# A change to a kernel

A Trainium2 kernel in raw Bass. Each change is traced through the code before it is run; then its result is given, and at the end why.

## The inputs

From the reference program:

~~~python
kernel_name = 'mk_adaln_d1_jaxref_r8_5775f3'
_drawn_inputs = setup_inputs
def setup_inputs(seed: int=0):
    np.random.seed(seed)
    _w = jnp.asarray
    def _L0_attn_setup():
        import jax, jax.numpy as jnp
        import numpy as np
        DT = 1.0
        N_HEAD = 16
        key = jax.random.key(seed)
        ks = jax.random.split(key, 10)
        B, T, D = (2, 256, 128)
        s = 1.0 / np.sqrt(D)
        return {'x': jax.random.normal(ks[0], (B, T, D), dtype=jnp.float32), 'Wq': jax.random.uniform(ks[1], (D, D), jnp.float32, -s, s), 'bq': jnp.zeros((D,), jnp.float32), 'Wk': jax.random.uniform(ks[2], (D, D), jnp.float32, -s, s), 'bk': jnp.zeros((D,), jnp.float32), 'Wv': jax.random.uniform(ks[3], (D, D), jnp.float32, -s, s), 'bv': jnp.zeros((D,), jnp.float32), 'Wo': jax.random.uniform(ks[4], (D, D), jnp.float32, -s, s), 'bo': jnp.zeros((D,), jnp.float32), 'alpha': jnp.float32(0.01)}
    _L0_attn_in = _L0_attn_setup()
    def _L0_ffn_setup():
        import jax, jax.numpy as jnp
        import numpy as np
        B, S, D = (2, 256, 128)
        E, K, F = (16, 2, 64)
        FS = 128
        key = jax.random.key(seed)
        ks = jax.random.split(key, 8)
        def w(k, shape, fan_in):
            return jax.random.normal(k, shape, jnp.float32) / np.sqrt(fan_in).astype(np.float32)
        return {'x': jax.random.normal(ks[0], (B, S, D), jnp.float32), 'Wr': w(ks[1], (D, E), D), 'Wg': w(ks[2], (E, D, F), D), 'Wu': w(ks[3], (E, D, F), D), 'Wd': w(ks[4], (E, F, D), F), 'Sg': w(ks[5], (D, FS), D), 'Su': w(ks[6], (D, FS), D), 'Sd': w(ks[7], (FS, D), FS)}
    _L0_ffn_in = _L0_ffn_setup()
    _L0_c = _w((lambda *s: np.random.randn(*s).astype(np.float32) * 0.05)(8, 128))
    _L0_wmod = _w((lambda *s: np.random.randn(*s).astype(np.float32) * 0.05)(128, 6 * 128) * 128 ** (-0.5))
    _d = {'L0_attn_x': _L0_attn_in['x'], 'L0_attn_Wq': _L0_attn_in['Wq'], 'L0_attn_bq': _L0_attn_in['bq'], 'L0_attn_Wk': _L0_attn_in['Wk'], 'L0_attn_bk': _L0_attn_in['bk'], 'L0_attn_Wv': _L0_attn_in['Wv'], 'L0_attn_bv': _L0_attn_in['bv'], 'L0_attn_Wo': _L0_attn_in['Wo'], 'L0_attn_bo': _L0_attn_in['bo'], 'L0_attn_alpha': _L0_attn_in['alpha'], 'L0_ffn_Wr': _L0_ffn_in['Wr'], 'L0_ffn_Wg': _L0_ffn_in['Wg'], 'L0_ffn_Wu': _L0_ffn_in['Wu'], 'L0_ffn_Wd': _L0_ffn_in['Wd'], 'L0_ffn_Sg': _L0_ffn_in['Sg'], 'L0_ffn_Su': _L0_ffn_in['Su'], 'L0_ffn_Sd': _L0_ffn_in['Sd'], 'L0_c': _L0_c, 'L0_wmod': _L0_wmod}
    _x0 = _d['L0_attn_x']
    _d['L0_attn_x'] = jax.random.normal(jax.random.fold_in(jax.random.key(seed), 1), (8, 256, 128), dtype=_x0.dtype)
    del _x0
    return _d
def setup_inputs(seed=0):
    import zlib
    import numpy as np
    out = dict(_drawn_inputs(seed))
    spreads = {'L0_attn_bq': (0.0, 0.8),
     'L0_attn_bk': (0.0, 0.8),
     'L0_attn_bv': (0.0, 0.564),
     'L0_attn_bo': (0.0, 0.313)}
    factors = {'L0_attn_Wq': 8.0,
     'L0_attn_Wk': 8.0,
     'L0_attn_Wv': 8.0,
     'L0_attn_Wo': 3.802,
     'L0_ffn_Wr': 3.323,
     'L0_ffn_Wg': 3.324,
     'L0_ffn_Wu': 3.144,
     'L0_ffn_Wd': 3.139}
    for name, (base, spread) in spreads.items():
        noise = np.random.default_rng([zlib.crc32(name.encode()), seed]).standard_normal(out[name].shape)
        drawn = base * np.exp(spread * noise) if base else spread * noise
        out[name] = jnp.asarray(drawn.astype(out[name].dtype))
    for name, factor in factors.items():
        out[name] = (out[name] * factor).astype(out[name].dtype)
    return out
~~~

## The kernel

This version passes the check below. Parts that the changes do not touch are left out, as marked.

~~~python
from contextlib import ExitStack
import numpy as np
import concourse.bass as bass
from concourse import mybir
F32 = mybir.dt.float32
F32R = mybir.dt.float32r
BF16 = mybir.dt.bfloat16
ALU = mybir.AluOpType
ACT = mybir.ActivationFunctionType
AX_X = mybir.AxisListType.X
P = 128
NB, SEQ, D = 8, 256, 128
HEADS, HD = 16, 8
E, FE, FS = 16, 64, 128
EPS = 1e-5
CHUNK = 512
NCHUNK = NB * SEQ // CHUNK
TT = CHUNK // P
BPC = CHUNK // SEQ
QUAD = 4
NG = HEADS // QUAD
STEPS = BPC * HEADS
QUADS = STEPS // QUAD
SLOTS = 4
# ... lines 25 to 27 left out
STACK = SLOTS * 16
PAIR = QUAD // 2
RING = 2 * QUAD
SB = QUAD
FR = 5
# ... lines 33 to 36 left out
Q_HI, Q_LO, K_LO, K_HI = range(4)
SLOT_BLOCKS = ((Q_HI, K_HI), (Q_HI, K_LO), (Q_LO, K_HI), (Q_LO, K_LO))
SPLITS = ((0, 5), (0, 6), (1, 0), (1, 2), (1, 4), (2, 0), (2, 2), (2, 4), (2, 6))
W_Q, W_K, W_V, W_O = range(4)
B_Q, B_K, B_V, B_O = range(4)
SA, CA1, SB_, CB1, GA, GB = range(6)
GA_IN, SB_IN, CB_IN, GB_IN = range(2, 6)
def build(nc, x, x_t, c_t, w_first, v_first, w_attn, vecs, alpha, w_r, w_gu, w_d, w_mod, lag, ident, out):
    x_v = x.rearrange("(n p) d -> p n d", p=P)
    cw_dram = nc.dram_tensor("cw_dram", [NCHUNK, E, CHUNK], F32)
    with ExitStack() as ctx:
        def sb(name, shape, dt=F32):
            return ctx.enter_context(nc.sbuf_tensor(name, shape, dt))
        def sem(name):
            return ctx.enter_context(nc.semaphore(name))
        id_f = sb("id_f", [P, P])
        decay = sb("decay", [P, BPC, SEQ])
        alpha_sb, nalpha = sb("alpha_sb", [P, 1]), sb("nalpha", [P, 1])
        wa_sb = sb("wa_sb", [P, 4, D])
        vec_sb = sb("vec_sb", [P, 4])
        wf_sb, vf_sb = sb("wf_sb", [P, 2, P]), sb("vf_sb", [P, 2, 3])
# ... lines 58 to 66 left out
        mod_t = sb("mod_t", [P, 6, NB])
# ... lines 68 to 75 left out
        xt = wgu_sb[:].rearrange("p u h d -> p (u h d)")[:, 0:NB * SEQ]
        xn, xn2 = sb("xn", [P, TT, D]), sb("xn2", [P, TT, D])
        nmean, nmr = sb("nmean", [P, TT]), sb("nmr", [P, TT])
        nmean2, nmr2 = sb("nmean2", [P, TT]), sb("nmr2", [P, TT])
        h_t, h2_t = sb("h_t", [P, CHUNK]), sb("h2_t", [P, CHUNK])
        h2_hi = sb("h2_hi", [P, NCHUNK, CHUNK], F32R)
        h2_lo = sb("h2_lo", [P, NCHUNK, CHUNK], F32R)
        qk = sb("qk", [P, 4, CHUNK], F32R)
        qk_st = sb("qk_st", [P, 2, NG, CHUNK], F32R)
        v_one = sb("v_one", [P, 2, TT * HEADS * VW + 16])
        sc = sb("sc", [P, RING, BPC, SEQ])
        mx = sb("mx", [P, RING, BPC])
        pr = sb("pr", [P, RING, BPC, SEQ])
        act = sc[:].rearrange("p n b k -> p n (b k)")
        gate_u = pr[:].rearrange("p n b k -> p n (b k)")
        o_t = sb("o_t", [P, 2, CHUNK])
        rsum = sb("rsum", [P, TT * QUAD, 2])
        attn = sb("attn", [P, TT * QUAD, 2, HD, 2])
        o_val, o_sum = sb("o_val", [P, CHUNK]), sb("o_sum", [P, CHUNK])
        attn_t = sb("attn_t", [P, CHUNK])
        lg = sb("lg", [P, TT, E + 8])
        top8 = sb("top8", [P, TT, 8])
        struck = sb("struck", [P, TT, E + 8])
        ex, rz, zs = sb("ex", [P, TT, E]), sb("rz", [P, TT]), sb("zs", [P, TT])
        cw = sb("cw", [P, TT, E])
        cw_t = sb("cw_t", [E, CHUNK])
        cwb = sb("cwb", [P, ROUTED, CHUNK])
        act_hi = sb("act_hi", [P, FR, CHUNK], F32R)
# ... lines 104 to 115 stand in the diff
            "cw_ok cwt_done cwt_ok cw_out "
# ... lines 117 to 122 stand in the diff
        s_out = sem("out_written")
        block = ctx.enter_context(nc.Block())
        def of_chunk(ap, c):
# ... lines 126 to 135 stand in the diff
            return ps_s[PAIR + n % PAIR]
        def seq_of(c, b):
            return xt[:, (c * BPC + b) * SEQ:(c * BPC + b + 1) * SEQ]
        def seq_cols(b):
            return slice(b * SEQ, b * SEQ + SEQ)
        @block.sync
        def _(sp):
            def load(ap, dram, done):
                sp.dma_start(ap, dram).then_inc(s[done], 16)
            load(x_all[:, 0:BPC, :], x_v[:, 0:BPC, :], "ld_x0")
            load(ct_sb[:], c_t, "ld_ct")
            load(wmod_sb[:, SA:CA1 + 1, :], w_mod[:, SA:CA1 + 1, :], "ld_mod")
            load(id_f[:], ident, "ld_id")
            load(x_all[:, BPC:TT, :], x_v[:, BPC:TT, :], "ld_x0b")
            load(wf_sb[:], w_first, "ld_first")
            load(decay[:], lag, "ld_decay")
            load(wmod_sb[:, GA_IN:, :], w_mod[:, GA_IN:, :], "ld_mod_b")
            load(wa_sb[:], w_attn, "ld_attn")
            load(x_all[:, TT:, :], x_v[:, TT:, :], "ld_x")
            def stack(c, g):
                if c:
                    if g == 0:
                        sp.wait_ge(s["qk_lo_ok"], c * 2 + 2)
                    sp.wait_ge(s["s_done"], (c - 1) * STEPS + 8 * g + 8)
# ... lines 160 to 170 stand in the diff
            def weights_in(c, u):
                if c:
                    sp.wait_ge(s["mul_done"], (c - 1) * ROUTED + u + 1)
                for k in range(2):
                    e = 2 * u + k
                    sp.dma_start(cwb[k * FE:k * FE + FE, u, :],
                                 cw_dram[c, e:e + 1, :].to_broadcast([FE, CHUNK])).then_inc(s_cwb[u], 16)
            def out_of(c):
                cols = slice(c * CHUNK, c * CHUNK + CHUNK)
                sp.dma_start(out[:, cols], xt[:, cols]).then_inc(s_out, 16)
            def move_rows(c, k):
                sp.wait_ge(s["ot_ok"], 2 * c + k + 1)
                if c:
                    sp.wait_ge(s["norm_ok"], c)
                sp.dma_start(o_sum[k:P:2, :], o_t[1 - k:P:2, k, :]).then_inc(s_sums[k], 16)
                sp.dma_start(o_val[k:P:2, :], o_t[k:P:2, k, :]).then_inc(s_vals[k], 16)
            for c in range(NCHUNK):
# ... lines 188 to 197 left out
                for k in {1: (0,), 2: (1,), NCHUNK - 1: (2, 3)}.get(c, ()):
                    sp.wait_ge(s["wlo_ok"], 2 * k + 2)
                    cols = slice(k * CHUNK, k * CHUNK + CHUNK)
                    sp.dma_start(xt[:, cols], x_t[:, cols]).then_inc(s_xt[k], 16)
            weights_out(0)
            sp.wait_ge(s["cw_out"], 16)
# ... lines 204 to 206 left out
            for c in range(NCHUNK):
                for u in range(ROUTED):
                    if c + 1 < NCHUNK:
                        if u == 0:
                            sp.wait_ge(s["cw_out"], 16 * (c + 2))
                        weights_in(c + 1, u)
                    if u == LAG_D + 2 and c:
                        sp.wait_ge(s["y_added"], c)
# ... lines 215 to 217 left out
            for b in range(BPC):
                cols = slice((NB - BPC + b) * SEQ, (NB - BPC + b + 1) * SEQ)
                sp.wait_ge(s["y_added"], NCHUNK + b)
                sp.dma_start(out[:, cols], xt[:, cols]).then_inc(s_out, 16)
            sp.wait_ge(s_out, 16 * (NCHUNK + 1))
        @block.gpsimd
        def _(pool):
# ... lines 225 to 227 left out
            def shift(c, mv_, nmean_, rstd_, nmr_, ready, mid, root, done):
                pool.wait_ge(s[ready], c + 1)
# ... lines 230 to 232 left out
                nc.gpsimd.tensor_tensor(nmr_[:], nmean_[:], rstd_[:], ALU.mult).then_inc(s[done], 1)
            def ln1_shift(c):
                shift(c, mv, nmean, rstd, nmr, "mv_ok", "nmean_ok", "rstd_ok", "nmr_ok")
            def ln2_shift(c):
                shift(c, mv2, nmean2, rstd2, nmr2, "mv2_ok", "nmean2_ok", "rstd2_ok", "nmr2_ok")
            def ln2_root(c):
                pool.wait_ge(s["mv2_ok"], c + 1)
                nc.gpsimd.tensor_scalar(var_e2[:], mv2[:, :, 1], 1.0, EPS, ALU.mult, ALU.add).then_inc(s["vare2_ok"], 1)
                pool.wait_ge(s["vare2_ok"], c + 1)
                nc.gpsimd.tensor_tensor(rstd2[:], var_e2[:], nhalf[:], ALU.pow).then_inc(s["rstd2_ok"], 1)
            def negdiff(i, q):
                for n in range(QUAD * q, QUAD * q + QUAD):
                    if i == 0 and n == 2 * QUAD:
                        ln1_shift(1)
                    if 0 < i < NCHUNK - 1 and n == QUAD + 1:
                        ln1_shift(i + 1)
                    if i and n == QUAD * (5 if i == NCHUNK - 1 else 7) + 1:
# ... lines 250 to 267 left out
            def root_first(tiles_, ready, mid, done):
                pool.wait_ge(s[ready], 1)
                nc.gpsimd.tensor_scalar(var_e[:, tiles_], mv[:, tiles_, 1], 1.0, EPS, ALU.mult, ALU.add).then_inc(s[mid], 1)
                pool.wait_ge(s[mid], 1)
                nc.gpsimd.tensor_tensor(rstd[:, tiles_], var_e[:, tiles_], nhalf[:, tiles_], ALU.pow).then_inc(s[done], 1)
# ... lines 273 to 283 left out
            pool.wait_ge(s["xn_ok"], 1)
# ... lines 285 to 287 left out
            for i in range(NCHUNK):
                for u in range(NU if i < NCHUNK - 1 else NU - 1):
                    pool.wait_ge(s["ahi_ok"], i * NU + u + 1)
                    nc.gpsimd.tensor_tensor(act_lo[:, (i * NU + u) % FR, :], act[:, (i * NU + u) % FR, :],
                                            act_hi[:, (i * NU + u) % FR, :].bitcast(F32), ALU.subtract).then_inc(s["alo_ok"], 1)
# ... lines 293 to 298 left out
        def _(act_e):
            def affine(dst, src, at, scale, bias):
                return nc.scalar.activation(dst, src, ACT.Identity, bias=bias[:, at:at + 1],
                                            scale=scale[:, at:at + 1])
            def h1(c):
                act_e.wait_ge(s["lnt_done"], c + 1)
# ... lines 305 to 307 left out
                last.then_inc(s["h_ok"], 1)
            def xn_of(c, rstd_, nmr_, dst, ready, done, tiles=range(TT)):
                act_e.wait_ge(s[ready], c + 1)
                for t in tiles:
                    last = nc.scalar.activation(dst[:, t, :], x_all[:, c * TT + t, :], ACT.Identity,
                                                bias=nmr_[:, t:t + 1], scale=rstd_[:, t:t + 1])
                if tiles[-1] == TT - 1:
                    last.then_inc(s[done], 1)
            def root_of(c, mv_, var_, rstd_, ready, mid, done):
                act_e.wait_ge(s[ready], c + 1)
                nc.scalar.activation(var_[:], mv_[:, :, 1], ACT.Ln, bias=eps[:, 0:1], scale=1.0).then_inc(s[mid], 1)
                act_e.wait_ge(s[mid], c + 1)
                nc.scalar.activation(rstd_[:], var_[:], ACT.Exp, scale=-0.5).then_inc(s[done], 1)
            def ln1_root(c):
                root_of(c, mv, var_e, rstd, "mv_ok", "vare_ok", "rstd_ok")
            def ln2_root(c):
                root_of(c, mv2, var_e2, rstd2, "mv2_ok", "vare2_ok", "rstd2_ok")
            def qk_hi_of(c, i, ps):
                act_e.wait_ge(s["qk_mm"], c * 2 + i + 1)
                if c and i == 0:
                    act_e.wait_ge(s_st[NG - 1], c * STACK)
                nc.scalar.activation(qk[:, (Q_HI, K_HI)[i], :], ps[:], ACT.Identity,
                                     bias=vec_sb[:, (B_Q, B_K)[i]:(B_Q, B_K)[i] + 1],
                                     scale=1.0).then_inc(s["qk_hi_ok"], 1)
            def v_take(c, ps):
                act_e.wait_ge(s["v_mm"], c + 1)
# ... lines 334 to 336 left out
                nc.scalar.activation(cells[:, :, VD:VD + 2 * HD:2], ps[:].rearrange("p (a d) -> p a d", d=HD),
                                     ACT.Copy).then_inc(s["v_ok"], 1)
            def out_t(c, k):
# ... lines 340 to 343 left out
                nc.scalar.activation(o_t[:, k, :], ps_o[:], ACT.Copy).then_inc(s["ot_ok"], 1)
            def exps(i, q, half):
                for n in range(QUAD * q + PAIR * half, QUAD * q + PAIR * half + PAIR):
                    act_e.wait_ge(s["t_done"], i * STEPS + n + 1)
                    if n % QUAD == 0 and (i or n >= RING):
                        act_e.wait_ge(s["pv_done"], i * QUADS + n // QUAD - 1)
                    nc.scalar.activation(pr[:, n % RING, :, :].rearrange("p a b -> p (a b)"), turn_bank(i, n)[:],
                                         ACT.Exp, scale=-1.0).then_inc(s["exp_done"], 1)
            def inverse_sums(c):
# ... lines 353 to 356 left out
                nc.scalar.activation(o_sum[:], o_sum[:], ACT.Exp, scale=-1.0).then_inc(s["rec_ok"], 1)
            def attn_take(c):
                act_e.wait_ge(s["at_done"], 1)
                nc.scalar.activation(attn_t[:], ps_m[:], ACT.Copy).then_inc(s["at_ok"], 1)
            def x2_take(c):
                act_e.wait_ge(s["rx_done"], c + 1)
                nc.scalar.activation(xs_of(c), ps_m[:].rearrange("p (t d) -> p t d", t=TT), ACT.Copy).then_inc(s["x2_ok"], 1)
            def h2(c):
# ... lines 365 to 367 left out
                for b in range(BPC):
                    last = affine(h2_t[:, seq_cols(b)], ps_m[:, seq_cols(b)], c * BPC + b,
                                  mod_t[:, CB1, :], mod_t[:, SB_, :])
# ... lines 371 to 374 left out
            def r_take(c):
# ... lines 376 to 378 left out
                nc.scalar.activation(lg[:, :, 0:E], ps_m[:, 0:TT * E].rearrange("p (t e) -> p t e", t=TT),
# ... lines 380 to 383 left out
            def weights_take(c):
                act_e.wait_ge(s["cwt_done"], c + 1)
                if c:
                    act_e.wait_ge(s["cw_out"], 16 * c)
                nc.scalar.activation(cw_t[:], ps_m[0:E, :], ACT.Copy).then_inc(s["cwt_ok"], 1)
            def split(k):
                if k == 0:
                    act_e.wait_ge(s["ld_ffn"], 48)
                nc.scalar.activation(wgu_hi[:, k, :, :], wgu_sb[:, k, :, :], ACT.Copy)
# ... lines 393 to 398 stand in the diff
                    x2_take(i - 1)
            def late(i, q):
                prev, nxt = i > 0, i < NCHUNK - 1
                if i == 0 and q == 1:
                    act_e.wait_ge(s["vone_ok"], 2)
# ... lines 404 to 410 stand in the diff
                if q == 0 and i > 1:
                    h2(i - 2)
                if q == 1 and prev:
                    out_t(i - 1, 1)
                if q == 1 and i > 1:
                    r_take(i - 2)
                if q == 2 and prev and nxt:
                    h1(i + 1)
                if q == 3 and nxt:
                    qk_hi_of(i + 1, 0, ps_m)
                if q == 6 and not nxt:
                    h2(i - 1)
                if q == 5 and nxt:
                    qk_hi_of(i + 1, 1, ps_m)
                if q == 4 and not nxt:
# ... lines 426 to 428 left out
                if q == 6 and nxt:
                    v_take(i + 1, ps_m)
                if q == (7 if nxt else 5) and i > 1:
                    weights_take(i - 2)
            def chunk(i):
                prev, nxt = i > 0, i < NCHUNK - 1
                for q in range(QUADS):
# ... lines 436 to 438 left out
                    elif prev:
# ... lines 440 to 443 left out
                    elif prev:
                        exps(i - 1, QUADS - 1, 1)
                    if q == 2 and prev:
# ... lines 447 to 449 left out
                    if q == 6 and not nxt:
                        h2_upper(i - 1)
                    if q == (7 if nxt else 5) and prev:
                        xn_of(i - 1, rstd2, nmr2, xn2, "nmr2_ok", "xn2_ok")
                    if q == 1 and prev and nxt:
                        xn_of(i + 1, rstd, nmr, xn, "nmr_ok", "xn_ok")
# ... lines 456 to 459 left out
            act_e.dma_start(vf_sb[:], v_first).then_inc(s["ld_vf"], 16)
            act_e.dma_start(alpha_sb[:], alpha.to_broadcast([P, 1])).then_inc(s["ld_decay"], 16)
            act_e.dma_start(vec_sb[:], vecs).then_inc(s["ld_attn"], 16)
            act_e.wait_ge(s["ld_ct"], 16)
            nc.scalar.activation(silu_c[:], ct_sb[:], ACT.Silu).then_inc(s["silu_ok"], 1)
            act_e.wait_ge(s["pool_init"], 1)
            act_e.wait_ge(s["eps_init"], 1)
            nc.scalar.preload_act_table_set("natural_log_exp_and_others")
# ... lines 468 to 480 stand in the diff
            act_e.wait_ge(s["nalpha_ok"], 1)
            nc.scalar.activation(decay[:], decay[:], ACT.Exp, scale=nalpha[:, 0:1]).then_inc(s["decay_raw"], 1)
# ... lines 483 to 491 stand in the diff
            r_take(NCHUNK - 2)
            exps(NCHUNK - 1, QUADS - 1, 1)
            router_exp(NCHUNK - 2)
            def upper(i, u):
                act_e.wait_ge(s["act_ok"], i * NU + u + 1)
                if i * NU + u >= FR:
                    act_e.wait_ge(s["down_done"], i * NU + u + 1 - FR)
                nc.scalar.activation(act_hi[:, (i * NU + u) % FR, :], act[:, (i * NU + u) % FR, :], ACT.Copy).then_inc(s["ahi_ok"], 1)
            c = NCHUNK - 1
            for i in range(NCHUNK):
                for u in range(NU):
# ... lines 503 to 513 left out
                    elif i:
# ... lines 515 to 540 left out
        def _(dve):
# ... lines 542 to 550 left out
            def qk_lo_of(c, i, ps):
                dve.wait_ge(s["qk_hi_ok"], c * 2 + i + 1)
                bias = vec_sb[:, (B_Q, B_K)[i]:(B_Q, B_K)[i] + 1]
                nc.vector.scalar_tensor_tensor(qk[:, (Q_LO, K_LO)[i], :], ps[:], bias,
                                               qk[:, (Q_HI, K_HI)[i], :].bitcast(F32), ALU.add,
                                               ALU.subtract).then_inc(s["qk_lo_ok"], 1)
# ... lines 557 to 561 left out
            def norm_tokens(k):
                heads = ps_m[:].rearrange("p (a l d h) -> p a l d h", l=2, d=HD, h=2)
# ... lines 564 to 566 left out
                nc.vector.tensor_tensor(attn[:, :, :, :, k], heads[:, :, :, :, k],
                                        rsum[:].unsqueeze(3).to_broadcast([P, TT * QUAD, 2, HD]),
                                        ALU.mult).then_inc(s["token_ok"], 1)
            def scaled_onto_x(c, b, ps, gate):
                at = c * BPC + b
                return nc.vector.scalar_tensor_tensor(seq_of(c, b), ps[:, seq_cols(b)], mod_t[:, gate, at:at + 1],
# ... lines 573 to 579 left out
            def h2_lo_of(c):
                dve.wait_ge(s["h2hi_ok"], c + 1)
                nc.vector.tensor_tensor(of_chunk(h2_lo, c), h2_t[:], of_chunk(h2_hi, c).bitcast(F32),
                                        ALU.subtract).then_inc(s["h2lo_ok"], 1)
# ... lines 584 to 588 left out
            def r_shift(c):
                dve.wait_ge(s["top_ok"], c + 1)
                nc.vector.tensor_tensor(ex[:], lg[:, :, 0:E], top8[:, :, 0:1].to_broadcast([P, TT, E]),
                                        ALU.subtract).then_inc(s["ls_ok"], 1)
# ... lines 593 to 600 left out
            def r_sum(c):
                dve.wait_ge(s["ex_ok"], c + 1)
                nc.vector.tensor_reduce(zs[:], ex[:], AX_X, ALU.add).then_inc(s["zs_ok"], 1)
# ... lines 604 to 615 left out
            def head(i, n):
                dve.wait_ge(s["s_done"], i * STEPS + n + 1)
                if i or n >= RING:
                    dve.wait_ge(s["t_done"], i * STEPS + n - RING + 1)
                for t in range(BPC):
                    last = nc.vector.tensor_tensor_reduce(
                        sc[:, n % RING, t, :], ps_s[n % SB][:, t * SEQ:t * SEQ + SEQ], decay[:, t, :],
                        float(HD) ** -0.5, NEG, ALU.mult, ALU.max, mx[:, n % RING, t:t + 1])
                last.then_inc(s["ttr_done"], 1)
# ... lines 625 to 635 left out
            def split(k):
                dve.wait_ge(s["whi_ok"], k + 1)
                nc.vector.tensor_tensor(wgu_lo[:, k, :, :], wgu_sb[:, k, :, :],
                                        wgu_hi[:, k, :, :].bitcast(F32), ALU.subtract)
                nc.vector.tensor_tensor(wd_lo[:, k, :], wd_sb[:, k, :], wd_hi[:, k, :].bitcast(F32),
                                        ALU.subtract).then_inc(s["wlo_ok"], 1)
            def early(i, q):
                if q == 4 and i < NCHUNK - 1:
                    qk_lo_of(i + 1, 0, ps_m)
# ... lines 645 to 649 left out
            def late(i, q):
                prev, nxt = i > 0, i < NCHUNK - 1
                if q == 0 and nxt:
                    if not prev:
                        dve.wait_ge(s["ld_x"], 16)
                    ln_stats(i + 1, stats, "stats_ok")
                    ln_mean(i + 1, stats, mv, "stats_ok", "mv_ok")
                if q == 3 and prev and nxt:
                    norm(i - 1)
                if q == (4 if nxt else 3) and prev:
                    residual(i - 1)
                if q == 5 and nxt:
                    qk_lo_of(i + 1, 1, ps_m)
                if q == (6 if nxt else 4) and prev:
# ... lines 664 to 666 left out
                if q == 7 and not nxt:
# ... lines 668 to 670 left out
                if i > 1:
# ... lines 672 to 676 left out
                    if q == (5 if nxt else 4):
                        route_c(i - 2)
            def chunk(i):
                for q in range(3 if i == 0 else 0, QUADS):
                    head(i, QUAD * q)
                    early(i, q)
                    for n in range(QUAD * q + 1, QUAD * q + QUAD):
                        head(i, n)
# ... lines 685 to 688 left out
            def stats_first(tiles_, loaded, st_done, done):
# ... lines 690 to 695 left out
                    last = nc.vector.bn_aggr(mv[:, t, :], stats[:, t, :])
                last.then_inc(s[done], 1)
            def xn_first(tiles_, ready, done):
                dve.wait_ge(s[ready], 1)
                for t in tiles_:
                    last = nc.vector.tensor_scalar(xn[:, t, :], x_all[:, t, :], mv[:, t, 0:1], rstd[:, t:t + 1],
                                                   ALU.subtract, ALU.mult)
# ... lines 703 to 711 stand in the diff
            nc.vector.tensor_copy(mod_t[:, SA, :], ps_s[0][:, 0:NB]).then_inc(s["modt_ok"], 1)
            nc.vector.tensor_scalar(mod_t[:, CA1, :], ps_s[0][:, NB:2 * NB], 1.0, None, ALU.add).then_inc(s["modt_ok"], 1)
            dve.wait_ge(s["ld_decay"], 32)
            nc.vector.tensor_scalar(nalpha[:], alpha_sb[:], -1.0, None, ALU.mult).then_inc(s["nalpha_ok"], 1)
            stats_first(range(BPC, TT), "ld_x0b", "stats_ok", "mv_ok")
            first_lo(0, 0)
            first_lo(0, 1)
# ... lines 719 to 732 stand in the diff
            nc.vector.tensor_copy(mod_t[:, SB_, :], ps_mod[:, 0:NB]).then_inc(s["modb_ok"], 1)
# ... lines 734 to 741 stand in the diff
                head(0, n)
            dve.wait_ge(s["gate_a"], 1)
            nc.vector.tensor_scalar(gate_s[:], gate, 0.0, 2.0, ALU.is_ge, ALU.mult).then_inc(s["gate_b"], 1)
            dve.wait_ge(s["gate_b"], 1)
            nc.vector.tensor_scalar(gate_s[:], gate_s[:], -1.0, None, ALU.add).then_inc(s["gate_b"], 1)
            dve.wait_ge(s["gate_b"], 2)
            nc.vector.tensor_tensor(gate_m[:], gate, gate_s[:], ALU.mult).then_inc(s["gate_c"], 1)
# ... lines 749 to 752 left out
            nc.vector.tensor_scalar(ga_bo[:], mod_t[:, GA, :], bo2[:, 0:1], None, ALU.mult).then_inc(s["gabo_ok"], 1)
# ... lines 754 to 800 left out
            nc.vector.tensor_tensor(act_lo[:, n % FR, :], act[:, n % FR, :], act_hi[:, n % FR, :].bitcast(F32),
                                    ALU.subtract).then_inc(s["alo_last"], 1)
# ... lines 803 to 806 left out
        def _(pe):
            def mm(o, l, r, start=True, stop=True, check=True, transpose=False):
                return nc.tensor.matmul(o, l, r, start=start, stop=stop, skip_group_check=not check,
                                        is_transpose=transpose or None)
            def transpose4(dst, src):
                for t in range(TT):
                    last = mm(dst[:, t * P:t * P + P], src[:, t, :], id_f[:], transpose=True)
# ... lines 814 to 816 left out
            def lnt(c):
                pe.wait_ge(s["xn_ok"], c + 1)
                transpose4(ps_m, xn).then_inc(s["lnt_done"], 1)
            def project(c, i, ps):
                pe.wait_ge(s["h_ok"], c + 1)
                mm(ps[:], wa_sb[:, (W_Q, W_K)[i], :], h_t[:]).then_inc(s["qk_mm"], 1)
            def project_v(c, ps):
                pe.wait_ge(s["h_ok"], c + 1)
                for t in range(TT):
                    last = mm(ps[:, t * P:t * P + P], h_t[:, t * P:t * P + P], wa_sb[:, W_V, :])
                last.then_inc(s["v_mm"], 1)
            def scores(i, q):
# ... lines 829 to 834 stand in the diff
                    pe.wait_ge(s["ttr_done"], i * STEPS + QUAD * q)
                for t in range(BPC):
                    for j in range(QUAD):
                        rows, q0 = slice(32 * j, 32 * j + 32), b * SEQ + t * P
                        last = mm(ps_s[j][:, t * SEQ:t * SEQ + SEQ], qk_st[rows, 0, g, q0:q0 + P],
                                  qk_st[rows, 1, g, b * SEQ:b * SEQ + SEQ])
                        if t == BPC - 1:
                            last.then_inc(s["s_done"], 1)
            def turn(i, q, half):
                for n in range(QUAD * q + PAIR * half, QUAD * q + PAIR * half + PAIR):
                    pe.wait_ge(s["nd_done"], i * STEPS + n + 1)
                    if (i or n >= 2) and turn_bank(i, n) in ps_t:
                        pe.wait_ge(s["exp_done"], i * STEPS + n - 1)
                    for kt in range(BPC):
                        for qt in range(BPC):
                            at = kt * SEQ + qt * P
                            last = mm(turn_bank(i, n)[:, at:at + P], sc[:, n % RING, qt, kt * P:kt * P + P], id_f[:],
                                      transpose=True)
                    last.then_inc(s["t_done"], 1)
            def values(i, q):
                g, b = q // BPC, q % BPC
                pe.wait_ge(s["exp_done"], i * STEPS + QUAD * q + QUAD)
                if q == 0:
                    pe.wait_ge(s["v_ok"], i + 1)
# ... lines 859 to 861 left out
                for kt in range(BPC):
                    for j in range(QUAD):
                        cell = (((b * BPC + kt) * NG + g) * QUAD + j) * VW + VD * (1 - g % 2) - g // 2
                        last = mm(ps_o[VW * j:VW * j + VW, b * SEQ:b * SEQ + SEQ],
                                  v_one[:, i % 2, cell:cell + VW], pr[:, (QUAD * q + j) % RING, kt, :],
                                  start=q % 4 == 0 and kt == 0, stop=q % 4 == 3 and kt == BPC - 1, check=False)
                last.then_inc(s["pv_done"], 1)
            def by_token(c, k):
                pe.wait_ge(s["ot_ok"], 2 * c + k + 1)
                transpose4(ps_m, o_t[:, k, :].rearrange("p (t k) -> p t k", t=TT)).then_inc(s["c_done"], 1)
            def attn_turn(c):
                pe.wait_ge(s["token_ok"], 2)
                transpose4(ps_m, attn[:].rearrange("p (t j) l d h -> p t (j l d h)", t=TT)).then_inc(s["at_done"], 1)
            def project_o(c):
# ... lines 876 to 879 left out
                mm(ps_m[:], wa_sb[:, W_O, :], attn_t[:]).then_inc(s["wo_done"], 1)
            def res_turn(c):
                pe.wait_ge(s["rt_ok"], c + 1)
                transpose4(ps_m, xt[:, c * CHUNK:c * CHUNK + CHUNK].rearrange("p (t k) -> p t k", t=TT)).then_inc(s["rx_done"], 1)
            def ln2t(c):
                pe.wait_ge(s["xn2_ok"], c + 1)
                transpose4(ps_m, xn2).then_inc(s["ln2t_done"], 1)
            def router(c):
                pe.wait_ge(s["h2t_ok"], c + 1)
                for t in range(TT):
                    last = mm(ps_m[:, t * E:t * E + E], h2_t[:, t * P:t * P + P], wr_sb[:])
                last.then_inc(s["r_done"], 1)
            def weights_turn(c):
                pe.wait_ge(s["cw_ok"], c + 1)
                for t in range(TT):
                    last = mm(ps_m[0:E, t * P:t * P + P], cw[:, t, :], id_f[:], transpose=True)
                last.then_inc(s["cwt_done"], 1)
            def early(i, q):
                nxt = i < NCHUNK - 1
                if q == 3 and i == 0:
                    pe.wait_ge(s["qk_lo_ok"], 2)
                    lnt(1)
                if q == 6 and i:
                    if nxt:
                        pe.wait_ge(s["qk_lo_ok"], 2 * i + 4)
# ... lines 905 to 908 left out
            def middle(i, q):
                if q == 5 and i < NCHUNK - 1:
                    if i:
                        pe.wait_ge(s["rt_ok"], i)
                    else:
                        pe.wait_ge(s["qk_lo_ok"], 3)
                    project(i + 1, 1, ps_m)
                if q == 4 and i == NCHUNK - 1:
                    res_turn(i - 1)
            def late(i, q):
                nxt = i < NCHUNK - 1
                if q == 0 and i > 1:
                    if i > 2:
                        pe.wait_ge(s["cwt_ok"], i - 2)
                    else:
                        pe.wait_ge(s["v_ok"], i + 1)
# ... lines 925 to 927 left out
                if q == 2 and i and nxt:
                    if i > 1:
                        pe.wait_ge(s["lg_ok"], i - 1)
                    else:
                        pe.wait_ge(s["v_ok"], i + 1)
                    lnt(i + 1)
                if q == 3 and nxt:
                    project(i + 1, 0, ps_m)
                if not nxt:
# ... lines 937 to 947 left out
                if q == 4 and i and nxt:
                    pe.wait_ge(s["qk_lo_ok"], 2 * i + 3)
                    project_o(i - 1)
                if q == 6 and nxt:
                    if i:
                        pe.wait_ge(s["x2_ok"], i)
                    else:
                        pe.wait_ge(s["qk_lo_ok"], 4)
                    project_v(i + 1, ps_m)
                if q == 7 and i > 1 and nxt:
                    pe.wait_ge(s["v_ok"], i + 2)
                    weights_turn(i - 2)
            def chunk(i):
                for q in range(QUADS):
                    if i or q:
                        scores(i, q)
                    early(i, q)
# ... lines 965 to 972 stand in the diff
                    middle(i, q)
                    if q > 1:
                        values(i, q - 2)
                    elif i:
                        values(i - 1, QUADS - 2 + q)
                    late(i, q)
                    if q:
                        turn(i, q - 1, 1)
                    elif i:
                        turn(i - 1, QUADS - 1, 1)
            def modulate_rest():
                pe.wait_ge(s["ld_mod_b"], 16)
                for k, m in enumerate((SB_IN, CB_IN, GA_IN, GB_IN)):
                    last = mm(ps_mod[:, k * NB:k * NB + NB], wmod_sb[:, m, :], silu_c[:])
                last.then_inc(s["modb_mm"], 1)
            def warm(n, ps=ps_o):
                for k in range(n):
                    mm(ps[:, 0:P], attn_t[:, 0:P], attn_t[:, 0:P])
            pe.wait_ge(s["warm_ok"], 1)
            warm(8)
            pe.wait_ge(s["ld_mod"], 16)
            pe.wait_ge(s["silu_ok"], 1)
            for k, m in enumerate((SA, CA1)):
                last = mm(ps_s[0][:, k * NB:k * NB + NB], wmod_sb[:, m, :], silu_c[:])
            last.then_inc(s["modt_mm"], 1)
# ... lines 998 to 1007 stand in the diff
            warm(3)
            pe.wait_ge(s["ld_first"], 16)
            pe.wait_ge(s["h_a"], 1)
            first(0, 0)
            first(0, 1)
            pe.wait_ge(s["modt_ok"], 2)
# ... lines 1014 to 1027 stand in the diff
            turn(NCHUNK - 1, QUADS - 1, 0)
            values(NCHUNK - 1, QUADS - 2)
            turn(NCHUNK - 1, QUADS - 1, 1)
            pe.wait_ge(s["wlo_ok"], NU)
            def part(i, u, half, done):
                dst, hi, lo = ps_gu[(2 * (i * NU + u) + half) % GU], of_chunk(h2_hi, i), of_chunk(h2_lo, i)
                mm(dst[:], wgu_hi[:, u, half, :], hi, stop=False)
                mm(dst[:], wgu_lo[:, u, half, :], hi, start=False, stop=False)
                mm(dst[:], wgu_hi[:, u, half, :], lo, start=False).then_inc(s[done], 1)
            def down(i, u):
# ... lines 1038 to 1041 left out
                hi, lo = act_hi[:, (i * NU + u) % FR, :], act_lo[:, (i * NU + u) % FR, :]
                mm(ps_y[i % 2][:], wd_hi[:, u, :], hi, start=u == 0, stop=False, check=False)
                mm(ps_y[i % 2][:], wd_lo[:, u, :], hi, start=False, stop=False, check=False)
                if end:
                    pe.wait_ge(s["alo_last"], 1)
                mm(ps_y[i % 2][:], wd_hi[:, u, :], lo, start=False, stop=u == NU - 1, check=False).then_inc(s["down_done"], 1)
            c = NCHUNK - 1
            for i in range(NCHUNK):
                if i:
                    pe.wait_ge(s["h2lo_ok"], i + 1)
                for u in range(NU):
# ... lines 1053 to 1055 left out
                    elif i:
# ... lines 1057 to 1059 left out
                    elif n > 2:
# ... lines 1061 to 1091 left out
_OUT = ("out_0_dram", (D, NB * SEQ))
def kernel(**inputs):
# ... lines 1094 to 1102 left out
    def by_slot(w):
        rest = range(4, 3 + w.ndim)
        return w.reshape(2, NG // 2, QUAD, HD, *w.shape[1:]).transpose(2, 1, 3, 0, *rest).reshape(w.shape)
    rows = np.arange(P)
    feature, slot = rows // 32 * HD + rows % 32 // SLOTS, rows % SLOTS
# ... lines 1108 to 1131 left out
~~~

## The check

Each version is built for the chip and then run in the instruction-level simulator with its race detector on. The run must end, and the outputs must be finite and agree with the reference within bounds. A version can fail by a data race, a semaphore race, a deadlock, NaN or inf, wrong values, a read of memory that it has not written, or a refusal by the build. The simulator fills memory that was never written with NaN and refuses most reads of bytes that still belong to an earlier tile. The race detector takes semaphore waits and drains, with what follows from them, as order. Queue order serves between TensorE's matmuls and transposes, except in the row-tile case below; on another engine it does not order a compute instruction's write after an earlier compute instruction's read, whatever the distance. It also counts as data races, when nothing orders them, two engines on one PSUM bank and 32-partition quadrant, reads included; two matmuls from different row tiles of one tiling mode into one bank and quadrant; and two Pool instructions in which different Q7 cores both read or both write the same 16 partitions, the cores being counted from each operand's start partition. A wait on an engine's compute instruction covers its earlier compute instructions. Most reads of SBUF or PSUM bytes last written under another tensor's name are refused, padding included.

## Change 1, to the kernel above

~~~diff
--- before.py
+++ after.py
@@ -104,12 +104,12 @@
         act_lo = sb("act_lo", [P, FR, CHUNK], F32R)
         bank = [ctx.enter_context(nc.psum_tensor(f"bank{i}", [P, CHUNK], F32)) for i in range(8)]
         ps_s, ps_t, ps_o, ps_m = bank[0:SB], bank[SB:SB + 2], bank[6], bank[7]
-        ps_first, ps_mod = (*ps_t, ps_m, ps_o), ps_o[:, P:2 * P]
+        ps_mod = ps_o[:, P:2 * P]
         ps_gu, ps_y = (*bank[0:SB], bank[6]), bank[SB:SB + 2]
         s = {n: sem(n) for n in (
             "ld_x0 ld_x0b ld_ct ld_id ld_vf ld_x xb_ok ld_mod ld_mod_b ld_first ld_attn ld_decay ld_ffn nalpha_ok decay_raw silu_ok modt_mm modt_ok modb_mm modb_ok "
             "stats_a mv_a vare_a rstd_a xn_a lnt_a h_a warm_ok first_mm first_hi first_ok bo_mm bo_ok gate_a gate_b gate_c gate_ok gabo_ok vone_ok pool_init eps_init lg_init whi_ok wlo_ok "
-            "stats_ok mv_ok vare_ok rstd_ok nmean_ok nmr_ok xn_ok lnt_done h_ok qk_mm qk_hi_ok qk_lo_ok v_mm v_ok "
+            "stats_ok mv_ok vare_ok rstd_ok nmean_ok nmr_ok xn_ok lnt_done h_ok qa_mm qa_hi qa_lo qk_mm qk_hi_ok qk_lo_ok v_mm v_ok "
             "s_done ttr_done nd_done t_done exp_done pv_done ot_ok c_done rs_ok token_ok ln_ok rec_ok norm_ok "
             "at_done at_ok wo_done rt_ok rx_done x2_ok stats2_ok mv2_ok vare2_ok rstd2_ok nmean2_ok nmr2_ok xn2_ok ln2t_done "
             "h2t_ok h2hi_ok h2lo_ok r_done lg_ok top_ok fill_ok ls_ok struck_ok ex_ok zs_ok rz_ok em_ok "
@@ -117,6 +117,7 @@
             "gate_done up_done silu_done mul_done act_ok ahi_ok alo_ok down_done "
             "y_added alo_last").split()}
         s_st = [sem(f"stacked{g}") for g in range(NG)]
+        s_sta = sem("stacked_first")
         s_cwb = [sem(f"cwb_in{u}") for u in range(ROUTED)]
         s_xt = [sem(f"ld_xt{c}") for c in range(NCHUNK)]
         s_sums, s_vals = [sem(f"sums_moved{k}") for k in range(2)], [sem(f"values_moved{k}") for k in range(2)]
@@ -126,10 +127,10 @@
             return ap[:, c, :]
         def xs_of(c):
             return x_all[:, c * TT:c * TT + TT, :]
-        def stack_slot(eng, g, slot):
+        def stack_slot(eng, g, slot, cols=slice(0, CHUNK), done=None):
             bq, bk = SLOT_BLOCKS[slot]
-            eng.dma_start(qk_st[slot:P:SLOTS, :, g, :].bitcast(F32),
-                          qk[32 * g:32 * g + 32, bq:bk + 1:bk - bq, :].bitcast(F32)).then_inc(s_st[g], 16)
+            eng.dma_start(qk_st[slot:P:SLOTS, :, g, cols].bitcast(F32),
+                          qk[32 * g:32 * g + 32, bq:bk + 1:bk - bq, cols].bitcast(F32)).then_inc(done or s_st[g], 16)
         def turn_bank(i, n):
             if i * STEPS + n < NCHUNK * STEPS - PAIR:
                 return ps_t[n % PAIR]
@@ -160,11 +161,17 @@
                     for slot in range(SLOTS):
                         stack_slot(sp, g, slot)
                     return
+                if g > 1:
+                    for slot in range(SLOTS):
+                        stack_slot(sp, g, slot)
+                    return
+                for slot, (done, count) in ((0, ("qa_hi", 2)), (2, ("qa_lo", 1)), (1, ("qa_lo", 2)), (3, ("qa_lo", 2))):
+                    sp.wait_ge(s[done], count)
+                    stack_slot(sp, g, slot, seq_cols(0), s_sta)
                 for slot, (done, count) in ((0, ("qk_hi_ok", 2)), (2, ("qk_lo_ok", 1)),
                                             (1, ("qk_lo_ok", 2)), (3, ("qk_lo_ok", 2))):
-                    if g == 1:
-                        sp.wait_ge(s[done], count)
-                    stack_slot(sp, g, slot)
+                    sp.wait_ge(s[done], count)
+                    stack_slot(sp, g, slot, seq_cols(1))
             def weights_out(c):
                 sp.wait_ge(s["cwt_ok"], c + 1)
                 sp.dma_start(cw_dram[c], cw_t[:]).then_inc(s["cw_out"], 16)
@@ -393,6 +400,8 @@
                 nc.scalar.activation(wd_hi[:, k, :], wd_sb[:, k, :], ACT.Copy).then_inc(s["whi_ok"], 1)
             def early(i, q):
                 last = i == NCHUNK - 1
+                if q == 2 and i == 0:
+                    ln1_root(1)
                 if q == 3 and i == 0:
                     h1(1)
                 if q == 6 and i and not last:
@@ -404,7 +413,7 @@
                     v_take(0, ps_m)
                 if i == 0 and q == 2:
                     xn_of(1, rstd, nmr, xn, "nmr_ok", "xn_ok")
-                if q == 1 and nxt:
+                if q == 1 and prev and nxt:
                     ln1_root(i + 1)
                 if q == (7 if nxt else 5) and prev:
                     ln2_root(i - 1)
@@ -468,13 +477,18 @@
             nc.scalar.activation(spare[:], nhalf[:], ACT.Exp)
             def h_first(b, ready, done):
                 act_e.wait_ge(s[ready], 1)
-                affine(h_t[:, seq_cols(b)], ps_first[2 + b][:, 0:SEQ], b, mod_t[:, CA1, :],
+                affine(h_t[:, seq_cols(b)], (ps_m, ps_o)[b][:, 0:SEQ], b, mod_t[:, CA1, :],
                        mod_t[:, SA, :]).then_inc(s[done], 1)
             def first_hi(b):
                 for k in range(2):
                     act_e.wait_ge(s["first_mm"], 2 * b + k + 1)
-                    nc.scalar.activation(act_hi[:, k, seq_cols(b)], ps_first[2 * b + k][:, 0:SEQ], ACT.Identity,
+                    nc.scalar.activation(act_hi[:, k, seq_cols(b)], ps_t[k][:, 0:SEQ], ACT.Identity,
                                          bias=vf_sb[:, k, 2:3], scale=vf_sb[:, k, 1:2]).then_inc(s["first_hi"], 1)
+            def qk_hi_seq(b, ready, done):
+                for i in range(2):
+                    act_e.wait_ge(s[ready], i + 1)
+                    nc.scalar.activation(qk[:, (Q_HI, K_HI)[i], seq_cols(b)], ps_m[:, seq_cols(i)], ACT.Identity,
+                                         bias=vec_sb[:, (B_Q, B_K)[i]:(B_Q, B_K)[i] + 1], scale=1.0).then_inc(s[done], 1)
             act_e.wait_ge(s["modt_ok"], 2)
             h_first(0, "lnt_a", "h_a")
             act_e.wait_ge(s["ld_decay"], 32)
@@ -483,9 +497,9 @@
             act_e.wait_ge(s["ld_vf"], 16)
             first_hi(0)
             h_first(1, "lnt_done", "h_ok")
+            qk_hi_seq(0, "qa_mm", "qa_hi")
             first_hi(1)
-            qk_hi_of(0, 0, ps_t[0])
-            qk_hi_of(0, 1, ps_t[1])
+            qk_hi_seq(1, "qk_mm", "qk_hi_ok")
             for i in range(NCHUNK):
                 chunk(i)
             exps(NCHUNK - 1, QUADS - 1, 0)
@@ -703,9 +717,16 @@
                 last.then_inc(s[done], 1)
             def first_lo(b, k):
                 dve.wait_ge(s["first_hi"], 2 * b + k + 1)
-                nc.vector.scalar_tensor_tensor(qk_st[:, k, 0, seq_cols(b)], ps_first[2 * b + k][:, 0:SEQ], vf_sb[:, k, 0:1],
+                nc.vector.scalar_tensor_tensor(qk_st[:, k, 0, seq_cols(b)], ps_t[k][:, 0:SEQ], vf_sb[:, k, 0:1],
                                                act_hi[:, k, seq_cols(b)].bitcast(F32), ALU.add,
                                                ALU.subtract).then_inc(s["first_ok"], 1)
+            def qk_lo_seq(b, ready, done):
+                for i in range(2):
+                    dve.wait_ge(s[ready], i + 1)
+                    bias = vec_sb[:, (B_Q, B_K)[i]:(B_Q, B_K)[i] + 1]
+                    nc.vector.scalar_tensor_tensor(qk[:, (Q_LO, K_LO)[i], seq_cols(b)], ps_m[:, seq_cols(i)], bias,
+                                                   qk[:, (Q_HI, K_HI)[i], seq_cols(b)].bitcast(F32), ALU.add,
+                                                   ALU.subtract).then_inc(s[done], 1)
             stats_first(range(0, BPC), "ld_x0", "stats_a", "mv_a")
             xn_first(range(0, BPC), "rstd_a", "xn_a")
             dve.wait_ge(s["modt_mm"], 1)
@@ -719,14 +740,14 @@
             xn_first(range(BPC, TT), "rstd_ok", "xn_ok")
             dve.wait_ge(s["lg_init"], 1)
             dve.wait_ge(s["decay_raw"], 1)
-            head(0, 0)
-            head(0, 1)
-            head(0, 2)
+            for n in range(QUAD):
+                head(0, n)
+            qk_lo_seq(0, "qa_hi", "qa_lo")
             first_lo(1, 0)
             first_lo(1, 1)
-            head(0, 3)
-            qk_lo_of(0, 0, ps_t[0])
-            qk_lo_of(0, 1, ps_t[1])
+            qk_lo_seq(1, "qk_hi_ok", "qk_lo_ok")
+            for n in range(QUAD, 2 * QUAD):
+                head(0, n)
             dve.wait_ge(s["bo_mm"], 1)
             dve.wait_ge(s["modb_mm"], 1)
             nc.vector.tensor_tensor(bo2[:], ps_o[:, 0:1], vec_sb[:, B_O:B_O + 1], ALU.add).then_inc(s["bo_ok"], 1)
@@ -734,8 +755,6 @@
             nc.vector.tensor_scalar(mod_t[:, CB1, :], ps_mod[:, NB:2 * NB], 1.0, None, ALU.add).then_inc(s["modb_ok"], 1)
             gate = mod_t[:, GA:GB + 1, :]
             nc.vector.tensor_copy(gate, ps_mod[:, 2 * NB:4 * NB].rearrange("p (m b) -> p m b", m=2)).then_inc(s["gate_a"], 1)
-            for n in range(QUAD, 2 * QUAD):
-                head(0, n)
             dve.wait_ge(s["nmr_ok"], 1)
             late(0, 0)
             for n in range(2 * QUAD, 3 * QUAD):
@@ -829,6 +848,8 @@
                 g, b = q // BPC, q % BPC
                 if i == 0 and g == 0:
                     pe.wait_ge(s["first_ok"], 2 * b + 2)
+                elif i == 0 and g == 1:
+                    pe.wait_ge((s_sta, s_st[g])[b], STACK)
                 elif b == 0:
                     pe.wait_ge(s_st[g], (i if g == 0 else i + 1) * STACK)
                 if i or q:
@@ -965,8 +986,8 @@
                     if q:
                         if i == 0 and q == 1:
                             modulate_rest()
+                            pe.wait_ge(s["qk_lo_ok"], 2)
                             project_v(0, ps_m)
-                            pe.wait_ge(s["qk_lo_ok"], 2)
                         turn(i, q - 1, 0)
                     elif i:
                         turn(i - 1, QUADS - 1, 0)
@@ -998,10 +1019,13 @@
             def lnt_first(b, ready, done):
                 pe.wait_ge(s[ready], 1)
                 for t in range(BPC * b, BPC * b + BPC):
-                    last = mm(ps_first[2 + b][:, t % BPC * P:t % BPC * P + P], xn[:, t, :], id_f[:], transpose=True)
+                    last = mm((ps_m, ps_o)[b][:, t % BPC * P:t % BPC * P + P], xn[:, t, :], id_f[:], transpose=True)
                 last.then_inc(s[done], 1)
             def first(b, k):
-                mm(ps_first[2 * b + k][:, 0:SEQ], wf_sb[:, k, :], h_t[:, seq_cols(b)]).then_inc(s["first_mm"], 1)
+                mm(ps_t[k][:, 0:SEQ], wf_sb[:, k, :], h_t[:, seq_cols(b)]).then_inc(s["first_mm"], 1)
+            def project_seq(b, done):
+                for i in range(2):
+                    mm(ps_m[:, seq_cols(i)], wa_sb[:, (W_Q, W_K)[i], :], h_t[:, seq_cols(b)]).then_inc(s[done], 1)
             warm(2)
             pe.wait_ge(s["ld_id"], 16)
             lnt_first(0, "xn_a", "lnt_a")
@@ -1014,14 +1038,13 @@
             warm(4)
             scores(0, 0)
             lnt_first(1, "xn_ok", "lnt_done")
-            warm(3, ps_m)
+            pe.wait_ge(s["ld_attn"], 32)
+            project_seq(0, "qa_mm")
             pe.wait_ge(s["h_ok"], 1)
             first(1, 0)
             first(1, 1)
-            pe.wait_ge(s["ld_attn"], 32)
-            project(0, 0, ps_t[0])
-            project(0, 1, ps_t[1])
-            pe.wait_ge(s["first_ok"], 4)
+            pe.wait_ge(s["qa_lo"], 2)
+            project_seq(1, "qk_mm")
             mm(ps_o[:, 0:1], wa_sb[:, W_O, :], vec_sb[:, B_V:B_V + 1]).then_inc(s["bo_mm"], 1)
             for i in range(NCHUNK):
                 chunk(i)
~~~

### Trace

1. Hunks in order.
 - `ps_first` is removed; `ps_mod` stays at `ps_o[:, P:2 * P]`. New semaphores: `qa_mm`, `qa_hi`, `qa_lo`, `stacked_first` (`s_sta`).
 - `stack_slot` gains `cols` and `done`. For chunk 0, group 1 is stacked per sequence (first half onto `s_sta`, second onto `s_st[1]`), and groups above 1 whole.
 - ACT: `ln1_root(1)` moves from `late(0,1)` to `early(0,2)`.
 - ACT: `h_first` reads `(ps_m, ps_o)[b]`, `first_hi` reads `ps_t[k]`, and the new `qk_hi_seq` reads halves of `ps_m` and writes halves of `qk`.
 - DVE: `first_lo` reads `ps_t[k]`; the new `qk_lo_seq` reads halves of `ps_m`; heads 0 to 7 are regrouped.
 - PE: `scores(0, 2)` and `scores(0, 3)` wait on `s_sta` and `s_st[1]`. The `qk_lo_ok` wait moves above `project_v(0, ps_m)`. `first` writes `ps_t[k]`, the new `project_seq` writes both halves of `ps_m`, and the `first_ok` 4 wait before the `bo_mm` matmul goes.

2. Stacking semaphores. For c = 0, g = 1, four DMAs increment `s_sta` to 64 and four increment `s_st[1]` to 64. STACK is 4 * 16 = 64. `scores(0, 2)` has g = 1, b = 0 and waits `s_sta` at 64; `scores(0, 3)` waits `s_st[1]` at 64. Does chunk 1 still count right? It waits (1 + 1) * 64 = 128 on `s_st[1]`, with 64 from chunk 0 and 64 from chunk 1. Each wait asks for the full sum, so no partial DMA count satisfies it. Groups 2 and 3 follow the group 1 waits on the same SP stream, `qk_lo_ok` at 2 included. The lines choosing the stacking order are left out.

3. Does the first half's stacking read finished `qk` columns? Slot 0 takes Q_HI and K_HI after `qa_hi` 2. Slot 2 takes Q_LO and K_HI after `qa_lo` 1; K_HI was already covered by the `qa_hi` 2 wait. Slots 1 and 3 need K_LO and wait `qa_lo` 2. The second half has the same shape with `qk_hi_ok` and `qk_lo_ok`. Column ranges 0:256 and 256:512 do not meet.

4. Is `ps_t` safe for reuse by `first(1, k)`? The b = 0 data is read by ACT (`first_hi`) and DVE (`first_lo`). PE ran `scores(0, 0)` earlier, whose wait is `first_ok` at 2, and each `first_lo` waits for its `first_hi`. Both readers are therefore done before the overwrite. The two k values use different banks, so an increment after each matmul exposes only a finished bank. `h_ok` orders the `h_t` columns 256:512.

5. Is `ps_m` free for `project_seq(0, ...)`? It held the first transpose, read by `h_first(0)`, which increments `h_a`; PE waited `h_a` at 1 before `first(0, 0)`. `ld_attn` at 32 covers `wa_sb` and `vec_sb`. The entry is ordered.

6. Now the inside of `project_seq(0, "qa_mm")`. The loop is `mm(ps_m[:, seq_cols(i)], ...).then_inc(s[done], 1)` for i = 0, 1.
 - i = 0 writes bank 7, columns 0:256, all 128 partitions, and `qa_mm` becomes 1.
 - i = 1 writes bank 7, columns 256:512, and `qa_mm` becomes 2.
 - ACT's i = 0 trip is `act_e.wait_ge(s[ready], i + 1)`, that is `qa_mm >= 1`, followed by a read of `ps_m[:, 0:256]`.
 
 Does anything order PE's i = 1 write with that ACT read? PE has no wait between its two matmuls, and ACT does not wait for `qa_mm` 2 before its first read. A bank is 2 KiB, 512 fp32 columns, and `ps_m` is `[P, CHUNK]` F32, exactly one bank. Both halves lie in one bank across all four quadrants. The Trainium skill's PSUM page says that a TensorE write and a ScalarE read on one bank and quadrant collide even at disjoint columns. This pair is unordered by any semaphore, and the check counts it as a data race.

7. The readers repeat the pattern. ACT's i = 0 activation raises `qa_hi` to 1. DVE's `qk_lo_seq(0, ...)` waits only `qa_hi >= 1` and then reads `ps_m[:, 0:256]`, while ACT's i = 1 trip, waiting only `qa_mm` 2, reads `ps_m[:, 256:512]`. No wait links the DVE i = 0 read to the ACT i = 1 read. Two engines read one bank and quadrant unordered, which the check also counts. The removed form had Q in `ps_t[0]` and K in `ps_t[1]`, so per-projection increments touched separate banks. The same two conflicts recur with `project_seq(1, "qk_mm")`, `qk_hi_seq(1, ...)` and `qk_lo_seq(1, ...)`.

8. Between the two sequences, PE waits `qa_lo` at 2. DVE's second subtract waits `qa_hi` 2, so both readers of both halves are finished before `project_seq(1, ...)` overwrites the bank. This boundary holds; the faults are within a sequence.

9. The removed `first_ok` 4 wait: the `bo_mm` matmul writes `ps_o[:, 0:1]`. The last reader of `ps_o` is now `h_first(1)`, covered by `h_ok` at 1. `first_lo(1, ...)` no longer touches `ps_o`. `scores(0, 1)` keeps its own `first_ok` 4 wait before reading the stacked tile. DVE reads `ps_o` only after both `bo_mm` and `modb_mm`, so `modulate_rest` does not overlap it there.

10. `project_v(0, ps_m)` overwrites `ps_m`. The moved `qk_lo_ok` 2 wait stands before it, and that count follows both ACT and DVE reads. It closes on that line.

11. Could a cycle stop the run first? DVE order: heads 0 to 3 need `scores(0, 0)`; `qk_lo_seq(0)` needs ACT's `qa_hi`, which needs `qa_mm`, issued by PE after `lnt_first(1)`; `first_lo(1)` needs `first(1)`, which needs only `h_ok`; `qk_lo_seq(1)` needs `project_seq(1)`, which needs `qa_lo`. ACT runs `h_first(1)`, `qk_hi_seq(0)`, `first_hi(1)`, `qk_hi_seq(1)`, the same order. Heads 4 to 7 need `scores(0, 1)`, which needs `first_ok` 4 and `ttr_done` 4, both issued earlier. DVE's `late(0, 0)` produces the mean that ACT's moved `ln1_root(1)` waits for; it depends on PE's `modulate_rest`, which comes before any exponential. No cycle shows in the printed lines.

12. Legality: each new VectorE instruction has one PSUM tensor input plus an SBUF tensor, output in SBUF; the matmul outputs are 256 fp32 columns. Nothing suggests a refusal. No new read precedes its writer.

13. Weighing. The values would come out right in a simulation that ignored banks, and the run would end. The unordered bank 7 accesses of step 6 (TensorE write against ScalarE read) exist on every schedule because no wait separates them, and they come first; step 7's pair follows. The forecast is a data race through a PSUM bank conflict.

Verdict before the run: it fails with a data race (chance of passing: 5 in 100).

### Result

The version failed with a data race.

~~~text
PsumBankConflict: PSUM bank conflict (core 0): Activation READ(bank7) and the earlier PE WRITE(bank7) both use PSUM bank 7, partitions 0-31, and nothing orders them: the earlier instruction is PE instruction #35 and engine Activation is only synchronized with PE instructions through #34.
Prior Instruction I-2655 :  PE Matmult out=[dt.float32@bank7_set+256:[[512, 128], [1, 256]]] in=[dt.float32@h_t_set:[[512, 128], [1, 256]], dt.float32@wa_sb_set+128:[[512, 128], [1, 128]]] start_tensor_calc=True stop_tensor_calc=True tile_size=(128, 128) tile_position=(0, 0)  update:S[qa_mm]++1
Current Instruction I-854 : ACT Activation wait:S[qa_mm]>=1 out=[dt.float32r@qk_set:[[2048, 128], [1, 256]]] in=[dt.float32@bank7_set:[[512, 128], [1, 256]], dt.float32@vec_sb_set:[[4, 128], [1, 1]], 1, 0] func=ActivationFunctionType.Identity  update:S[qa_hi]++1
~~~

## Trying a fix

Steps 6 and 7 found it: PE #35 is the second `qa_mm` matmul on bank 7, while Activation's wait reaches only #34. Both readers need a wait of 2, which also orders DVE after ACT and covers the second sequence.

~~~diff
--- before.py
+++ after.py
@@ -487,5 +487,5 @@
             def qk_hi_seq(b, ready, done):
                 for i in range(2):
-                    act_e.wait_ge(s[ready], i + 1)
+                    act_e.wait_ge(s[ready], 2)
                     nc.scalar.activation(qk[:, (Q_HI, K_HI)[i], seq_cols(b)], ps_m[:, seq_cols(i)], ACT.Identity,
                                          bias=vec_sb[:, (B_Q, B_K)[i]:(B_Q, B_K)[i] + 1], scale=1.0).then_inc(s[done], 1)
@@ -723,5 +723,5 @@
             def qk_lo_seq(b, ready, done):
                 for i in range(2):
-                    dve.wait_ge(s[ready], i + 1)
+                    dve.wait_ge(s[ready], 2)
                     bias = vec_sb[:, (B_Q, B_K)[i]:(B_Q, B_K)[i] + 1]
                     nc.vector.scalar_tensor_tensor(qk[:, (Q_LO, K_LO)[i], seq_cols(b)], ps_m[:, seq_cols(i)], bias,
~~~

In each sequence ACT now reads `ps_m` after both matmuls, and DVE after both ACT reads; PE's existing waits on `qa_lo` and `qk_lo_ok` at 2 guard the reuse. The counts are reached without a cycle, since ACT's second read needs no result of DVE's reads in the same sequence. What remains is a fault the first one hid, such as the `qk` overwrite for chunk 1 or the left-out scheduling lines. Chance of passing: 84 in 100.

The patched version passed the check.

The pass confirms the patch: waits of 2 order both PE writes before the ACT reads and both ACT reads before the DVE reads, in both sequences. It cures the fault and keeps the split into sequences. It gives up the overlaps between engines that the shared bank forbids. The two waits were not tested singly, and the patched version was not run on a chip. Neither risk that the forecast named showed in the check.

## Why change 1 failed

The rule that decides is per bank and 32-partition quadrant, in the check and in the Trainium skill's PSUM page. That page measured collisions at disjoint columns, with error 1004 and mostly wrong data for the reader, so a chip is exposed too; this kernel was not run on one. Before the change, Q in `ps_t[0]` and K in `ps_t[1]` lay in separate banks.

The trace in hindsight. The forecast was right, and step 6 decided it. Step 7's second conflict, DVE's first read against ACT's second in bank 7, is unordered in the printed code, but the failing run stopped before reporting it; the patched version orders the two reads, and the repeat for the second sequence is gone likewise. Step 2 marked the stacking-order lines as left out. Step 11's "before any exponential" is true of those in `exps` but not of all: ACT runs the `ACT.Exp` on `decay` before `first_hi(1)`, which `modulate_rest` follows. Step 11's freedom from a cycle was not settled by the failing run, which stopped early; the patched version, whose waits ask for more, ran to the end.

To carry over. When two matmul results that were in separate PSUM banks are moved into halves of one bank, check that each reader of the first half is ordered with the second matmul, before it or after it, and that two reading engines are ordered with each other, wherever they touch the same 32-partition quadrant; disjoint columns do not separate them.
